# A change to a kernel

A Trainium2 kernel in raw Bass. Each change is traced through the code before it is run; then its result is given, and at the end why.

## The inputs

From the reference program:

~~~python
kernel_name = 'mk_early_fusion_d2_tok_img1024_r4_4190af'
~~~

The reference program's inputs, by name, type and shape:

~~~text
x: float32 [16, 3, 96, 96]
txt: float32 [16, 77, 256]
L0_tok_W: float32 [768, 256]
L0_tok_b: float32 [256]
L0_tok_cls_token: float32 [1, 1, 256]
L0_attn_Wqkv: float32 [256, 768]
L0_attn_bqkv: float32 [768]
L0_attn_Wproj: float32 [256, 256]
L0_attn_bproj: float32 [256]
L0_ffn_W1: float32 [8, 256, 1024]
L0_ffn_b1: float32 [8, 1024]
L0_ffn_W2: float32 [8, 1024, 256]
L0_ffn_b2: float32 [8, 256]
L0_ffn_Wr: float32 [256, 8]
L0_ffn_br: float32 [8]
L1_attn_qkv_w: float32 [256, 256]
L1_attn_temp: float32 [16, 1]
L1_attn_out_w: float32 [256, 256]
L1_attn_out_b: float32 [256]
L1_ffn_weight: float32 [256, 256]
L1_ffn_bias: float32 [256]
L1_ffn_so_conv_w: float32 [64, 4]
L1_ffn_so_conv_b: float32 [64]
L1_ffn_so_gamma: float32 [64]
L1_ffn_so_beta: float32 [64]
L1_ffn_so_lin_w: float32 [256, 64]
L1_ffn_so_lin_b: float32 [256]
L1_ffn_si_conv_w: float32 [64, 4]
L1_ffn_si_conv_b: float32 [64]
L1_ffn_si_gamma: float32 [64]
L1_ffn_si_beta: float32 [64]
L1_ffn_si_lin_w: float32 [256, 64]
L1_ffn_si_lin_b: float32 [256]
~~~

## The kernel

This version passes the check below. Parts that the changes do not touch are left out, as marked.

~~~python
from contextlib import ExitStack
import concourse.bass as bass
from concourse import mybir
F32 = mybir.dt.float32
BF16 = mybir.dt.bfloat16
ALU = mybir.AluOpType
ACT = mybir.ActivationFunctionType
AX = mybir.AxisListType
B = 16
T = 114
NP = 36
C = 256
KT = C // 128
PK = 768 // 128
GB = 4
G = B // GB
GT = GB * T
NH, HD = 16, 16
HQ = 4
NQ = NH // HQ
E = 8
HID = 1024
HT = HID // 128
EPS = 1e-5
TOPK = 32
NEG = -1.0e30
def early_fusion(nc: bass.Bass, patches, h_base, tok_w, wkv, wq, bkv, bq, wproj, bproj, mask4, ident,
                 w1, b1, w2, b2, wr, br, tssa_w, temp, head_of, head_to, out_w, out_b,
                 conv_col, conv_mask, conv_b, gamma, beta, lin_w, lin_b, ffn_w, ffn_bias, out):
    with ExitStack() as ctx:
        def sb(name, shape, dt=F32):
            return ctx.enter_context(nc.sbuf_tensor(name, shape, dt))
        def sem(name):
            return ctx.enter_context(nc.semaphore(name))
        bank = [ctx.enter_context(nc.psum_tensor(f"bank{i}", [128, 512], F32)) for i in range(8)]
        H = sb("h", [T, B, C])
        ID = sb("identity", [128, 128])
        EP = sb("eps", [128, 1])
        ONE = sb("ones_row", [1, 128])
        XN = sb("x_normed", [T, GB, C])
        XT = sb("x_normed_T", [128, KT, GT])
        ST = sb("ln_stats", [T, B, 6])
        MV = sb("ln_mean_var", [T, B, 2])
        SD = sb("ln_std", [T, B])
        RS = sb("ln_rstd", [T, B])
        h_loaded = sem("h_loaded")
# ... lines 47 to 62 left out
        with ExitStack() as p1:
            PT = p1.enter_context(nc.sbuf_tensor("patches_T", [128, GB // 2, PK, 128], F32))
            TW = p1.enter_context(nc.sbuf_tensor("tok_w", [128, PK, C], F32))
# ... lines 66 to 116 left out
        with ExitStack() as p2:
            def psb(name, shape, dt=F32):
                return p2.enter_context(nc.sbuf_tensor(name, shape, dt))
            WKV = psb("wkv", [128, KT, NH * 32])
            WQ = psb("wq", [128, KT, NH * 32])
            BKV = psb("bkv", [128, NH])
            BQ = psb("bq", [128, NH])
            WP = psb("wproj", [128, KT, C])
            BP = psb("bproj", [T, C])
            MF = psb("mask4_f", [T, GT])
            MK = psb("mask4", [T, GT], BF16)
            IB = psb("identity_bf", [128, 128], BF16)
            KV = psb("kv_T", [128, T * NH])
            Q = psb("q_T", [128, T * NH])
            VS = psb("v_rows", [T, NH, GB, 32])
            PR = psb("probs", [T, 2, GB, GT])
            PTR = psb("probs_T", [T, 2, GB, GT])
            MX = psb("row_max", [T, GB, HQ])
            YT = psb("y_T", [128, 2, GT])
            RD = psb("row_sum_recip", [T, HQ, GB])
            YN = psb("y_normed", [T, GB, C])
            YNT = psb("y_normed_T", [128, KT, GT])
# ... lines 139 to 145 left out
            y_in_psum, yT_ready, yrow_in_psum, y_normed, rd_made = (sem(n) for n in ("y_psum", "yT", "yrow_psum", "y_normed", "rd_made"))
# ... lines 147 to 344 left out
        with ExitStack() as p3:
            def psb(name, shape, dt=F32):
                return p3.enter_context(nc.sbuf_tensor(name, shape, dt))
            X2T = psb("moe_x_T", [128, KT, B * T])
            WG = psb("expert_weight", [T, E, B])
            W1 = psb("w1", [128, 2, KT, HID])
            W2 = psb("w2", [128, 2, HT, C])
            B1 = psb("b1", [128, 2, HT])
            WR = psb("wr", [128, KT, E])
            BR = psb("br", [E, 1])
            B2 = psb("b2", [E, C])
            LT = psb("logits_T", [E, GT])
            LG = psb("logits", [T, GB, E])
            M8 = psb("logits_sorted", [T, GB, E])
            KEEP = psb("kept", [T, GB, E])
            EX = psb("gate_exp", [T, GB, E])
            SM = psb("gate_sum", [T, GB])
            GT8 = psb("gates", [T, GB, E])
            GTT = psb("gates_T", [E, GT])
            HB = psb("hidden", [128, 4, GT])
            ld, wld = sem("router_loaded"), [sem(f"experts_loaded{i}") for i in range(2)]
            xn_ready, xnT_in_psum, xnT_ready = sem("m_xn"), sem("m_xnT_psum"), sem("m_xnT")
            lT_in_psum, lT_ready, l_in_psum = sem("lT_psum"), sem("lT"), sem("l_psum")
            gate, gate_exp, gT_in_psum, gT_ready = sem("gate"), sem("gate_exp_made"), sem("gT_psum"), sem("gT")
            bias_in_psum, bias_added = sem("b2_psum"), sem("b2_added")
            hid_in_psum, hid_ready, y_in_psum, y_added = (sem(n) for n in ("hid_psum", "hid", "moe_y_psum", "moe_added"))
            st_made = sem("m_stats_made")
            on_vector, on_scalar = finish_norm("ln2")
# ... lines 373 to 378 left out
            with nc.Block() as block:
                @block.sync
                def _(sp):
                    for dst, src in ((WR, wr), (BR, br), (B2, b2)):
                        sp.dma_start(dst[:], src).then_inc(ld, 16)
                    load_expert(sp, 0, 0)
                    load_expert(sp, 1, 1)
                @block.scalar
                def _(act):
                    on_scalar(act)
                    act.wait_ge(ld, 48)
                    with act.Fori(0, G) as g:
                        for k in range(KT):
                            act.wait_ge(xnT_in_psum, g * KT + k + 1)
                            act.activation(X2T[:, k, bass.ds(g * GT, GT)], bank[4 + k][:, 0:GT], ACT.Copy).then_inc(xnT_ready, 1)
                        act.wait_ge(lT_in_psum, g + 1)
                        act.activation(LT[:], bank[0][0:E, 0:GT], ACT.Identity, bias=BR[:]).then_inc(lT_ready, 1)
                        act.wait_ge(gate, g * 7 + 3)
                        act.activation(EX[:], EX[:], ACT.Exp).then_inc(gate_exp, 1)
                        act.wait_ge(gT_in_psum, g + 1)
                        act.activation(GTT[:], bank[2][0:E, 0:GT], ACT.Copy).then_inc(gT_ready, 1)
                @block.vector
                def _(dve):
                    on_vector(dve)
                    dve.sem_inc(bias_added, GB)
                    with dve.Fori(0, G) as g:
                        normalise(dve, g, xn_ready)
                        dve.wait_ge(l_in_psum, g + 1)
                        dve.tensor_copy(LG[:], bank[1][0:T, 0:GB * E].rearrange("p (b e) -> p b e", e=E)).then_inc(gate, 1)
                        after(dve, gate, g * 7 + 1)
                        for b in range(GB):
                            ins = dve.max(M8[:, b, :], LG[:, b, :])
                        ins.then_inc(gate, 1)
                        dve.wait_ge(gate, g * 7 + 2)
                        dve.tensor_tensor(KEEP[:], LG[:], M8[:, :, 1:2].to_broadcast([T, GB, E]), ALU.is_ge)
                        dve.tensor_tensor(EX[:], LG[:], M8[:, :, 0:1].to_broadcast([T, GB, E]), ALU.subtract).then_inc(gate, 1)
                        dve.wait_ge(gate_exp, g + 1)
                        dve.tensor_tensor(EX[:], EX[:], KEEP[:], ALU.mult).then_inc(gate, 1)
                        dve.wait_ge(gate, g * 7 + 4)
                        dve.tensor_reduce(SM[:], EX[:], AX.X, ALU.add).then_inc(gate, 1)
                        dve.wait_ge(gate, g * 7 + 5)
                        dve.reciprocal(SM[:], SM[:]).then_inc(gate, 1)
                        dve.wait_ge(gate, g * 7 + 6)
                        dve.tensor_tensor(WG[:, :, bass.ds(g * GB, GB)].rearrange("p e b -> p b e"), EX[:],
                                          SM[:].rearrange("p (b a) -> p b a", a=1).to_broadcast([T, GB, E]), ALU.mult)
                        dve.tensor_tensor(GT8[:], EX[:],
                                          SM[:].rearrange("p (b a) -> p b a", a=1).to_broadcast([T, GB, E]), ALU.mult).then_inc(gate, 1)
                        for j in range(GB):
                            b = g * GB + j
                            dve.wait_ge(bias_in_psum, g * GB + j + 1)
                            dve.tensor_tensor(row(H, b), bank[3 + 4 * (j % 2)][0:T, 0:C], row(H, b), ALU.add).then_inc(bias_added, 1)
                    dve.wait_ge(gate, 7 * G)
                    dve.wait_ge(bias_added, B + GB)
                @block.tensor
                def _(pe):
                    pe.wait_ge(ld, 48)
                    with pe.Fori(0, G) as g:
                        pe.wait_ge(xn_ready, g * GB + GB)
                        for k in range(KT):
                            for b in range(GB):
                                mm = pe.transpose(bank[4 + k][:, b * T:b * T + T], XN[:, b, k * 128:k * 128 + 128], ID[0:T, 0:T])
                            mm.then_inc(xnT_in_psum, 1)
                        pe.wait_ge(xnT_ready, g * KT + KT)
                        for k in range(KT):
                            mm = pe.matmul(bank[0][0:E, 0:GT], WR[:, k, :], X2T[:, k, bass.ds(g * GT, GT)], start=k == 0, stop=k == KT - 1)
                        mm.then_inc(lT_in_psum, 1)
                        after(pe, lT_ready, g + 1)
                        for b in range(GB):
                            mm = pe.transpose(bank[1][0:T, b * E:b * E + E], LT[:, b * T:b * T + T], ID[0:E, 0:E])
                        mm.then_inc(l_in_psum, 1)
                        pe.wait_ge(gate, g * 7 + 7)
                        for b in range(GB):
                            mm = pe.transpose(bank[2][0:E, b * T:b * T + T], GT8[:, b, :], ID[0:T, 0:T])
                        mm.then_inc(gT_in_psum, 1)
                        pe.wait_ge(gT_ready, g + 1)
                        for b in range(GB):
                            pe.wait_ge(bias_added, g * GB + b + GB - 1)
                            pe.matmul(bank[3 + 4 * (b % 2)][0:T, 0:C], GTT[:, b * T:b * T + T], B2[:, :], start=True, stop=True).then_inc(bias_in_psum, 1)
            with nc.Block() as block:
                @block.sync
                def _(sp):
                    with sp.Fori(1, E // 2) as p:
                        for s in range(2):
                            sp.wait_ge(y_in_psum, p * (2 * G * GB) + (s - 1) * G * GB)
                            load_expert(sp, p * 2 + s, s)
                @block.scalar
                def _(act):
                    act.sem_inc(hid_ready, 2)
                    with act.Fori(0, E // 2) as p:
                        for s in range(2):
                            with act.Fori(0, G) as g:
                                act.wait_ge(wld[s], p * 48 + 48)
                                u = p * (2 * G) + g + s * G
                                for i in range(HT):
                                    act.wait_ge(hid_in_psum, u * HT + i + 1)
                                    act.activation(HB[:, i % 4, :], bank[4 + i % 2][:, 0:GT], ACT.Gelu, bias=B1[:, s, i:i + 1]).then_inc(hid_ready, 1)
                @block.vector
                def _(dve):
                    dve.sem_inc(y_added, GB)
                    with dve.Fori(0, E // 2) as p:
                        for s in range(2):
                            with dve.Fori(0, G) as g:
                                u = p * (2 * G) + g + s * G
                                for j in range(GB):
                                    b = g * GB + j
                                    dve.wait_ge(y_in_psum, u * GB + j + 1)
                                    wge = WG[:, bass.ds(p * 2 + s, 1), bass.ds(b, 1)].rearrange("p a c -> p (a c)")
                                    dve.scalar_tensor_tensor(out=row(H, b), in0=bank[j][0:T, 0:C], scalar=wge,
                                                             in1=row(H, b), op0=ALU.mult, op1=ALU.add).then_inc(y_added, 1)
                    dve.wait_ge(y_added, E * B + GB)
                    for b in range(B):
                        dve.bn_stats(ST[:, b, :], H[:, b, :]).then_inc(st_made, 1)
                    dve.wait_ge(st_made, B)
                @block.tensor
                def _(pe):
                    with pe.Fori(0, E // 2) as p:
                        for s in range(2):
                            with pe.Fori(0, G) as g:
                                pe.wait_ge(wld[s], p * 48 + 48)
                                u = p * (2 * G) + g + s * G
                                def hidden(i):
                                    pe.wait_ge(hid_ready, u * HT + i + 1)
                                    for k in range(KT):
                                        mm = pe.matmul(bank[4 + i % 2][:, 0:GT], W1[:, s, k, i * 128:i * 128 + 128],
                                                       X2T[:, k, bass.ds(g * GT, GT)], start=k == 0, stop=k == KT - 1)
                                    mm.then_inc(hid_in_psum, 1)
                                hidden(0)
                                for i in range(HT):
                                    if i + 1 < HT:
                                        hidden(i + 1)
                                    pe.wait_ge(hid_ready, u * HT + i + 3)
                                    if i == 0:
                                        pe.wait_ge(y_added, u * GB + GB)
                                    for b in range(GB):
                                        mm = pe.matmul(bank[b][0:T, 0:C], HB[:, i % 4, b * T:b * T + T], W2[:, s, i, :],
                                                       start=i == 0, stop=i == HT - 1)
                                        if i == HT - 1:
                                            mm.then_inc(y_in_psum, 1)
        with ExitStack() as p4:
            def psb(name, shape, dt=F32):
                return p4.enter_context(nc.sbuf_tensor(name, shape, dt))
            AW = psb("tssa_w", [128, KT, C])
            OW = psb("out_w", [128, KT, C])
            OB = psb("out_b", [T, C])
            TM = psb("temp", [T, NH])
            HO = psb("head_of", [128, KT, NH])
            HTO = psb("head_to", [NH, KT, 128])
            WT = psb("w_T", [128, KT, GT])
            WSQ = psb("w_sq_T", [128, KT, GT])
            NS = psb("norm_sq", [128, KT, GB])
            RI = psb("head_of_scaled", [128, KT, GB, NH])
            SC = psb("tssa_score", [T, GB, NH])
            SX = psb("tssa_max", [T, GB])
            PI = psb("pi", [T, GB, NH])
            PIT = psb("pi_T", [NH, GT])
            AA = psb("pi_w_sq", [128, KT, GT])
            DOT = psb("dots", [128, KT, GB])
            SP_ = psb("pi_sum", [128, KT, GB])
            OT = psb("tssa_out_T", [128, KT, GT])
# ... lines 538 to 543 left out
            NC_ = 18
# ... lines 545 to 665 left out
        with ExitStack() as p5:
            def psb(name, shape, dt=F32):
                return p5.enter_context(nc.sbuf_tensor(name, shape, dt))
            CC = psb("conv_col", [128, KT, 2])
            CM = psb("conv_mask", [128, KT, 64])
            CWT = psb("conv_w", [128, KT, 128])
            CB = psb("conv_b", [128, 1])
            GA = psb("gamma", [128, 1])
            BE = psb("beta", [128, 1])
            LW = psb("lin_w", [128, C])
            LB = psb("lin_b", [1, 2 * C])
            FW = psb("ffn_w", [128, KT, C])
            FB = psb("ffn_bias", [T, C])
            XC = psb("gate_pre", [128, B * T])
            XA = psb("gate_act", [128, B * T])
            FU = psb("full", [T, B, C])
            X4 = psb("x_kept", [T, B, C])
            CST = psb("bn_stats", [128, G, 6])
            CMV = psb("bn_mean_var", [128, 2])
            CS = psb("bn_scale_bias", [128, 4])
# ... lines 686 to 764 left out
            NB = 2
            XAB = psb("gate_act_step", [128, NB, T])
            M8 = psb("top8", [T, NB, 2, 8])
            NM = psb("neg_max", [T, NB, 2])
            EE = psb("score_exp", [T, NB, 2, C])
            E8 = psb("top8_exp", [T, NB, 2, 8])
            REM = psb("score_rest", [T, NB, 2, C])
            SS = psb("score_sum", [T, NB, 2])
            XS = psb("x_sparse", [T, NB, C])
            OS = psb("out_sparse", [T, NB, C])
            XST = psb("x_sparse_T", [128, NB, KT, T])
            OO = psb("out_tile", [T, NB, C])
            xab, l_in_psum, m8, ee, top, xs_ready, xsT_in_psum, xsT, in_psum, oo, stored = (
                sem(n) for n in ("xab", "ffn_l_psum", "m8", "ee", "topk", "xs", "xsT_psum", "xsT", "in_psum", "oo", "stored"))
            NT = 10 * NB
# ... lines 780 to 879 left out
def _layout(i):
# ... lines 881 to 900 left out
    o["bkv"] = np.tile(np.concatenate([bb[1], bb[2]], -1).T, (GB, 1))
    o["bq"] = np.tile(np.concatenate([bb[0], np.zeros_like(bb[0])], -1).T, (GB, 1))
    o["wproj"] = kt(a["L0_attn_Wproj"])
    rep = lambda v: np.tile(v.reshape(1, -1), (T, 1))
    o["bproj"] = rep(a["L0_attn_bproj"])
    m = np.where(np.arange(T)[None, :] <= np.arange(T)[:, None], 0.0, NEG)
    o["mask4"] = np.tile(m, (1, HQ)).astype(f)
# ... lines 908 to 914 left out
    o["tssa_w"] = kt(a["L1_attn_qkv_w"].T)
# ... lines 916 to 931 left out
def kernel(**inputs):
# ... lines 933 to 937 left out
    args = {k: nc.dram_tensor(f"in_{k}", v.shape, _mybir.dt.from_np(v.dtype), kind="ExternalInput").ap() for k, v in arrays.items()}
    args["out"] = nc.dram_tensor("out", (B, T, C), F32, kind="ExternalOutput").ap()
# ... lines 940 to 943 left out
~~~

## The check

Each version is built for the chip and then run in the instruction-level simulator with its race detector on. The run must end, and the outputs must be finite and agree with the reference within bounds. A version can fail by a data race, a semaphore race, a deadlock, NaN or inf, wrong values, a read of memory that it has not written, or a refusal by the build. The simulator fills memory that was never written with NaN and refuses most reads of bytes that still belong to an earlier tile.

## Change 1, to the kernel above

~~~diff
--- before.py
+++ after.py
@@ -24,8 +24,15 @@
 EPS = 1e-5
 TOPK = 32
 NEG = -1.0e30
+I32 = mybir.dt.int32
+NBLK = -(-B * T // 128)
+ROW = C + E
+RAT = [0]
+for _w in (128, NBLK + 1, 1, 1, 1, E * B, E * B, T):
+    RAT.append(RAT[-1] + _w)
+RCOLS = RAT[-1]
 def early_fusion(nc: bass.Bass, patches, h_base, tok_w, wkv, wq, bkv, bq, wproj, bproj, mask4, ident,
-                 w1, b1, w2, b2, wr, br, tssa_w, temp, head_of, head_to, out_w, out_b,
+                 w1, b1, w2, b2, wr, br, route_consts, tssa_w, temp, head_of, head_to, out_w, out_b,
                  conv_col, conv_mask, conv_b, gamma, beta, lin_w, lin_b, ffn_w, ffn_bias, out):
     with ExitStack() as ctx:
         def sb(name, shape, dt=F32):
@@ -33,6 +40,8 @@
         def sem(name):
             return ctx.enter_context(nc.semaphore(name))
         bank = [ctx.enter_context(nc.psum_tensor(f"bank{i}", [128, 512], F32)) for i in range(8)]
+        x_rows = nc.dram_tensor("x_rows", (B * T + 128, ROW), F32, kind="Internal").ap()
+        h_rows = nc.dram_tensor("h_rows", (B * T + 128, C), F32, kind="Internal").ap()
         H = sb("h", [T, B, C])
         ID = sb("identity", [128, 128])
         EP = sb("eps", [128, 1])
@@ -345,175 +354,329 @@
         with ExitStack() as p3:
             def psb(name, shape, dt=F32):
                 return p3.enter_context(nc.sbuf_tensor(name, shape, dt))
-            X2T = psb("moe_x_T", [128, KT, B * T])
-            WG = psb("expert_weight", [T, E, B])
+            XG = psb("moe_rows", [T, B, ROW])
+            KEEPB = psb("kept_bf", [T, E, B], BF16)
             W1 = psb("w1", [128, 2, KT, HID])
             W2 = psb("w2", [128, 2, HT, C])
             B1 = psb("b1", [128, 2, HT])
-            WR = psb("wr", [128, KT, E])
-            BR = psb("br", [E, 1])
-            B2 = psb("b2", [E, C])
-            LT = psb("logits_T", [E, GT])
-            LG = psb("logits", [T, GB, E])
-            M8 = psb("logits_sorted", [T, GB, E])
-            KEEP = psb("kept", [T, GB, E])
-            EX = psb("gate_exp", [T, GB, E])
-            SM = psb("gate_sum", [T, GB])
-            GT8 = psb("gates", [T, GB, E])
-            GTT = psb("gates_T", [E, GT])
-            HB = psb("hidden", [128, 4, GT])
-            ld, wld = sem("router_loaded"), [sem(f"experts_loaded{i}") for i in range(2)]
-            xn_ready, xnT_in_psum, xnT_ready = sem("m_xn"), sem("m_xnT_psum"), sem("m_xnT")
-            lT_in_psum, lT_ready, l_in_psum = sem("lT_psum"), sem("lT"), sem("l_psum")
-            gate, gate_exp, gT_in_psum, gT_ready = sem("gate"), sem("gate_exp_made"), sem("gT_psum"), sem("gT")
-            bias_in_psum, bias_added = sem("b2_psum"), sem("b2_added")
-            hid_in_psum, hid_ready, y_in_psum, y_added = (sem(n) for n in ("hid_psum", "hid", "moe_y_psum", "moe_added"))
-            st_made = sem("m_stats_made")
-            on_vector, on_scalar = finish_norm("ln2")
+            RC = psb("route_consts", [128, RCOLS])
+            IDX = psb("token_of_slot", [128, E, NBLK], I32)
+            TB = psb("expert_counts", [1, 3 * E], I32)
+            iota1, thr, pidx, pad, negpad, bidx, reset, tri = (RC[:, a:b] for a, b in zip(RAT[:-1], RAT[1:]))
+            wld = [sem(f"experts_loaded{i}") for i in range(2)]
             def load_expert(sp, e, s):
                 for dst, src in ((W1[:, s], w1), (W2[:, s], w2), (B1[:, s], b1)):
                     src = src[e] if isinstance(e, int) else src[bass.ds(e, 1)]
                     if not isinstance(e, int):
                         src = src.rearrange("a p k n -> (a p) k n") if len(src.shape) == 4 else src.rearrange("a p k -> (a p) k")
                     sp.dma_start(dst, src).then_inc(wld[s], 16)
-            with nc.Block() as block:
-                @block.sync
-                def _(sp):
-                    for dst, src in ((WR, wr), (BR, br), (B2, b2)):
-                        sp.dma_start(dst[:], src).then_inc(ld, 16)
-                    load_expert(sp, 0, 0)
-                    load_expert(sp, 1, 1)
-                @block.scalar
-                def _(act):
-                    on_scalar(act)
-                    act.wait_ge(ld, 48)
-                    with act.Fori(0, G) as g:
-                        for k in range(KT):
-                            act.wait_ge(xnT_in_psum, g * KT + k + 1)
-                            act.activation(X2T[:, k, bass.ds(g * GT, GT)], bank[4 + k][:, 0:GT], ACT.Copy).then_inc(xnT_ready, 1)
-                        act.wait_ge(lT_in_psum, g + 1)
-                        act.activation(LT[:], bank[0][0:E, 0:GT], ACT.Identity, bias=BR[:]).then_inc(lT_ready, 1)
-                        act.wait_ge(gate, g * 7 + 3)
-                        act.activation(EX[:], EX[:], ACT.Exp).then_inc(gate_exp, 1)
-                        act.wait_ge(gT_in_psum, g + 1)
-                        act.activation(GTT[:], bank[2][0:E, 0:GT], ACT.Copy).then_inc(gT_ready, 1)
-                @block.vector
-                def _(dve):
-                    on_vector(dve)
-                    dve.sem_inc(bias_added, GB)
-                    with dve.Fori(0, G) as g:
-                        normalise(dve, g, xn_ready)
-                        dve.wait_ge(l_in_psum, g + 1)
-                        dve.tensor_copy(LG[:], bank[1][0:T, 0:GB * E].rearrange("p (b e) -> p b e", e=E)).then_inc(gate, 1)
-                        after(dve, gate, g * 7 + 1)
-                        for b in range(GB):
-                            ins = dve.max(M8[:, b, :], LG[:, b, :])
-                        ins.then_inc(gate, 1)
-                        dve.wait_ge(gate, g * 7 + 2)
-                        dve.tensor_tensor(KEEP[:], LG[:], M8[:, :, 1:2].to_broadcast([T, GB, E]), ALU.is_ge)
-                        dve.tensor_tensor(EX[:], LG[:], M8[:, :, 0:1].to_broadcast([T, GB, E]), ALU.subtract).then_inc(gate, 1)
-                        dve.wait_ge(gate_exp, g + 1)
-                        dve.tensor_tensor(EX[:], EX[:], KEEP[:], ALU.mult).then_inc(gate, 1)
-                        dve.wait_ge(gate, g * 7 + 4)
-                        dve.tensor_reduce(SM[:], EX[:], AX.X, ALU.add).then_inc(gate, 1)
-                        dve.wait_ge(gate, g * 7 + 5)
-                        dve.reciprocal(SM[:], SM[:]).then_inc(gate, 1)
-                        dve.wait_ge(gate, g * 7 + 6)
-                        dve.tensor_tensor(WG[:, :, bass.ds(g * GB, GB)].rearrange("p e b -> p b e"), EX[:],
-                                          SM[:].rearrange("p (b a) -> p b a", a=1).to_broadcast([T, GB, E]), ALU.mult)
-                        dve.tensor_tensor(GT8[:], EX[:],
-                                          SM[:].rearrange("p (b a) -> p b a", a=1).to_broadcast([T, GB, E]), ALU.mult).then_inc(gate, 1)
-                        for j in range(GB):
-                            b = g * GB + j
-                            dve.wait_ge(bias_in_psum, g * GB + j + 1)
-                            dve.tensor_tensor(row(H, b), bank[3 + 4 * (j % 2)][0:T, 0:C], row(H, b), ALU.add).then_inc(bias_added, 1)
-                    dve.wait_ge(gate, 7 * G)
-                    dve.wait_ge(bias_added, B + GB)
-                @block.tensor
-                def _(pe):
-                    pe.wait_ge(ld, 48)
-                    with pe.Fori(0, G) as g:
-                        pe.wait_ge(xn_ready, g * GB + GB)
-                        for k in range(KT):
+            with ExitStack() as p3a:
+                def psb(name, shape, dt=F32):
+                    return p3a.enter_context(nc.sbuf_tensor(name, shape, dt))
+                WR = psb("wr", [128, KT, E])
+                BR = psb("br", [E, 1])
+                B2 = psb("b2", [E, C])
+                LT = psb("logits_T", [E, GT])
+                LG = psb("logits", [T, GB, E])
+                M8 = psb("logits_sorted", [T, GB, E])
+                KEEP = psb("kept", [T, GB, E])
+                EX = psb("gate_exp", [T, GB, E])
+                SM = psb("gate_sum", [T, GB])
+                GT8 = psb("gates", [T, GB, E])
+                GTT = psb("gates_T", [E, GT])
+                ZR = psb("zero_rows", [128, ROW])
+                ld = sem("router_loaded")
+                xn_ready, xnT_in_psum, xnT_ready = sem("m_xn"), sem("m_xnT_psum"), sem("m_xnT")
+                lT_in_psum, lT_ready, l_in_psum = sem("lT_psum"), sem("lT"), sem("l_psum")
+                gate, gate_exp, gT_in_psum, gT_ready = sem("gate"), sem("gate_exp_made"), sem("gT_psum"), sem("gT")
+                bias_in_psum, bias_added = sem("b2_psum"), sem("b2_added")
+                x_copied, zeros_set, rows_stored = sem("x_copied"), sem("zeros_set"), sem("rows_stored")
+                on_vector, on_scalar = finish_norm("ln2")
+                with nc.Block() as block:
+                    @block.sync
+                    def _(sp):
+                        for dst, src in ((WR, wr), (BR, br), (B2, b2), (RC, route_consts)):
+                            sp.dma_start(dst[:], src).then_inc(ld, 16)
+                        load_expert(sp, 0, 0)
+                        load_expert(sp, 1, 1)
+                        sp.wait_ge(zeros_set, 1)
+                        sp.dma_start(x_rows[B * T:, :], ZR[:]).then_inc(rows_stored, 16)
+                        sp.dma_start(h_rows[B * T:, :], ZR[:, 0:C]).then_inc(rows_stored, 16)
+                        with sp.Fori(0, G) as g:
+                            four = bass.ds(g * GB, GB)
+                            sp.wait_ge(x_copied, g + 1)
+                            sp.wait_ge(gate, g * 7 + 7)
+                            sp.dma_start(x_rows[0:B * T, :].rearrange("(b t) c -> t b c", t=T)[:, four, :], XG[:, four, :]).then_inc(rows_stored, 16)
+                            sp.wait_ge(bias_added, g * GB + 2 * GB)
+                            sp.dma_start(h_rows[0:B * T, :].rearrange("(b t) c -> t b c", t=T)[:, four, :], H[:, four, :]).then_inc(rows_stored, 16)
+                        sp.wait_ge(rows_stored, 16 * (2 + 2 * G))
+                    @block.gpsimd
+                    def _(pool):
+                        pool.memset(ZR[:], 0.0).then_inc(zeros_set, 1)
+                        with pool.Fori(0, G) as g:
+                            after(pool, xn_ready, g * GB + GB)
+                            pool.tensor_copy(XG[:, bass.ds(g * GB, GB), 0:C], XN[:]).then_inc(x_copied, 1)
+                    @block.scalar
+                    def _(act):
+                        on_scalar(act)
+                        act.wait_ge(ld, 64)
+                        with act.Fori(0, G) as g:
+                            for k in range(KT):
+                                act.wait_ge(xnT_in_psum, g * KT + k + 1)
+                                act.activation(XT[:, k, :], bank[4 + k][:, 0:GT], ACT.Copy).then_inc(xnT_ready, 1)
+                            act.wait_ge(lT_in_psum, g + 1)
+                            act.activation(LT[:], bank[0][0:E, 0:GT], ACT.Identity, bias=BR[:]).then_inc(lT_ready, 1)
+                            act.wait_ge(gate, g * 7 + 3)
+                            act.activation(EX[:], EX[:], ACT.Exp).then_inc(gate_exp, 1)
+                            act.wait_ge(gT_in_psum, g + 1)
+                            act.activation(GTT[:], bank[2][0:E, 0:GT], ACT.Copy).then_inc(gT_ready, 1)
+                    @block.vector
+                    def _(dve):
+                        on_vector(dve)
+                        dve.sem_inc(bias_added, GB)
+                        with dve.Fori(0, G) as g:
+                            four = bass.ds(g * GB, GB)
+                            normalise(dve, g, xn_ready)
+                            dve.wait_ge(l_in_psum, g + 1)
+                            dve.tensor_copy(LG[:], bank[1][0:T, 0:GB * E].rearrange("p (b e) -> p b e", e=E)).then_inc(gate, 1)
+                            after(dve, gate, g * 7 + 1)
                             for b in range(GB):
-                                mm = pe.transpose(bank[4 + k][:, b * T:b * T + T], XN[:, b, k * 128:k * 128 + 128], ID[0:T, 0:T])
-                            mm.then_inc(xnT_in_psum, 1)
-                        pe.wait_ge(xnT_ready, g * KT + KT)
-                        for k in range(KT):
-                            mm = pe.matmul(bank[0][0:E, 0:GT], WR[:, k, :], X2T[:, k, bass.ds(g * GT, GT)], start=k == 0, stop=k == KT - 1)
-                        mm.then_inc(lT_in_psum, 1)
-                        after(pe, lT_ready, g + 1)
-                        for b in range(GB):
-                            mm = pe.transpose(bank[1][0:T, b * E:b * E + E], LT[:, b * T:b * T + T], ID[0:E, 0:E])
-                        mm.then_inc(l_in_psum, 1)
-                        pe.wait_ge(gate, g * 7 + 7)
-                        for b in range(GB):
-                            mm = pe.transpose(bank[2][0:E, b * T:b * T + T], GT8[:, b, :], ID[0:T, 0:T])
-                        mm.then_inc(gT_in_psum, 1)
-                        pe.wait_ge(gT_ready, g + 1)
-                        for b in range(GB):
-                            pe.wait_ge(bias_added, g * GB + b + GB - 1)
-                            pe.matmul(bank[3 + 4 * (b % 2)][0:T, 0:C], GTT[:, b * T:b * T + T], B2[:, :], start=True, stop=True).then_inc(bias_in_psum, 1)
-            with nc.Block() as block:
-                @block.sync
-                def _(sp):
-                    with sp.Fori(1, E // 2) as p:
+                                ins = dve.max(M8[:, b, :], LG[:, b, :])
+                            ins.then_inc(gate, 1)
+                            dve.wait_ge(gate, g * 7 + 2)
+                            second = M8[:, :, 1:2].to_broadcast([T, GB, E])
+                            dve.tensor_tensor(KEEPB[:, :, four].rearrange("p e b -> p b e"), LG[:], second, ALU.is_ge)
+                            dve.tensor_tensor(KEEP[:], LG[:], second, ALU.is_ge)
+                            dve.tensor_tensor(EX[:], LG[:], M8[:, :, 0:1].to_broadcast([T, GB, E]), ALU.subtract).then_inc(gate, 1)
+                            dve.wait_ge(gate_exp, g + 1)
+                            dve.tensor_tensor(EX[:], EX[:], KEEP[:], ALU.mult).then_inc(gate, 1)
+                            dve.wait_ge(gate, g * 7 + 4)
+                            dve.tensor_reduce(SM[:], EX[:], AX.X, ALU.add).then_inc(gate, 1)
+                            dve.wait_ge(gate, g * 7 + 5)
+                            dve.reciprocal(SM[:], SM[:]).then_inc(gate, 1)
+                            dve.wait_ge(gate, g * 7 + 6)
+                            inv = SM[:].rearrange("p (b a) -> p b a", a=1).to_broadcast([T, GB, E])
+                            dve.tensor_tensor(XG[:, four, C:C + E], EX[:], inv, ALU.mult)
+                            dve.tensor_tensor(GT8[:], EX[:], inv, ALU.mult).then_inc(gate, 1)
+                            for j in range(GB):
+                                b = g * GB + j
+                                dve.wait_ge(bias_in_psum, g * GB + j + 1)
+                                dve.tensor_tensor(row(H, b), bank[3 + 4 * (j % 2)][0:T, 0:C], row(H, b), ALU.add).then_inc(bias_added, 1)
+                            dve.wait_ge(x_copied, g + 1)
+                        dve.wait_ge(gate, 7 * G)
+                        dve.wait_ge(bias_added, B + GB)
+                    @block.tensor
+                    def _(pe):
+                        pe.wait_ge(ld, 64)
+                        with pe.Fori(0, G) as g:
+                            pe.wait_ge(xn_ready, g * GB + GB)
+                            for k in range(KT):
+                                for b in range(GB):
+                                    mm = pe.transpose(bank[4 + k][:, b * T:b * T + T], XN[:, b, k * 128:k * 128 + 128], ID[0:T, 0:T])
+                                mm.then_inc(xnT_in_psum, 1)
+                            pe.wait_ge(xnT_ready, g * KT + KT)
+                            for k in range(KT):
+                                mm = pe.matmul(bank[0][0:E, 0:GT], WR[:, k, :], XT[:, k, :], start=k == 0, stop=k == KT - 1)
+                            mm.then_inc(lT_in_psum, 1)
+                            after(pe, lT_ready, g + 1)
+                            for b in range(GB):
+                                mm = pe.transpose(bank[1][0:T, b * E:b * E + E], LT[:, b * T:b * T + T], ID[0:E, 0:E])
+                            mm.then_inc(l_in_psum, 1)
+                            pe.wait_ge(gate, g * 7 + 7)
+                            for b in range(GB):
+                                mm = pe.transpose(bank[2][0:E, b * T:b * T + T], GT8[:, b, :], ID[0:T, 0:T])
+                            mm.then_inc(gT_in_psum, 1)
+                            pe.wait_ge(gT_ready, g + 1)
+                            for b in range(GB):
+                                pe.wait_ge(bias_added, g * GB + b + GB - 1)
+                                pe.matmul(bank[3 + 4 * (b % 2)][0:T, 0:C], GTT[:, b * T:b * T + T], B2[:, :], start=True, stop=True).then_inc(bias_in_psum, 1)
+            with ExitStack() as p3b:
+                def psb(name, shape, dt=F32):
+                    return p3b.enter_context(nc.sbuf_tensor(name, shape, dt))
+                TRI = psb("before", [T, T], BF16)
+                ONES = psb("ones_bf", [T, 128], BF16)
+                CN = psb("count", [T, E * B])
+                INC = psb("count_incl", [T, E * B])
+                P1 = psb("place", [T, E * B])
+                GE = psb("place_ge", [T, E * B, NBLK + 1], BF16)
+                HI = psb("place_block", [T, E * B])
+                LO = psb("place_lane", [T, E * B])
+                OH = psb("block_onehot", [T, E * B, 3, NBLK], BF16)
+                OL = psb("lane_onehot", [T, 2, B, 128], BF16)
+                LS = psb("slot_sums", [128, E, 3, NBLK])
+                IDF = psb("slot_token", [128, E, NBLK])
+                PF = psb("slot_pad", [128, E, NBLK])
+                NGE = psb("block_used", [1, E, NBLK])
+                TF = psb("counts_f", [1, 3 * E])
+                chain, count_in_psum, lane_made, list_in_psum = sem("list_chain"), sem("count_psum"), sem("lane_made"), sem("list_psum")
+                with nc.Block() as block:
+                    @block.tensor
+                    def _(pe):
+                        pe.wait_ge(chain, 2)
+                        keep = KEEPB[:].rearrange("p e b -> p (e b)")
+                        pe.matmul(bank[0][0:T, 0:E * B], TRI[:], keep, start=True, stop=True)
+                        pe.matmul(bank[1][:, 0:E * B], ONES[:], keep, start=True, stop=True).then_inc(count_in_psum, 1)
+                        for e in range(E):
+                            pe.wait_ge(lane_made, e + 1)
+                            for b in range(B):
+                                mm = pe.matmul(bank[2][:, e * 3 * NBLK:(e + 1) * 3 * NBLK], OL[:, e % 2, b, :],
+                                               OH[:, e * B + b].rearrange("p k j -> p (k j)"), start=b == 0, stop=b == B - 1)
+                            mm.then_inc(list_in_psum, 1)
+                    @block.vector
+                    def _(dve):
+                        n = [0]
+                        def link(ins):
+                            n[0] += 1
+                            ins.then_inc(chain, 1)
+                            dve.wait_ge(chain, n[0])
+                        def last(t, k):
+                            return t.rearrange("p (n a) -> p n a", a=1).to_broadcast([t.shape[0], t.shape[1], k])
+                        def mid(t, k):
+                            return t.rearrange("p (a n) -> p a n", a=1).to_broadcast([t.shape[0], k, t.shape[1]])
+                        link(dve.tensor_copy(TRI[:], tri[0:T]))
+                        link(dve.memset(ONES[:], 1.0))
+                        dve.wait_ge(count_in_psum, 1)
+                        link(dve.tensor_copy(CN[:], bank[1][0:T, 0:E * B]))
+                        link(dve.tensor_tensor_scan(INC[:], reset[0:T], CN[:], 0.0, ALU.mult, ALU.add))
+                        link(dve.tensor_tensor(P1[:], bank[0][0:T, 0:E * B], CN[:], ALU.subtract))
+                        link(dve.tensor_tensor(P1[:], P1[:], INC[:], ALU.add))
+                        link(dve.scalar_tensor_tensor(out=P1[:], in0=P1[:], scalar=1.0, in1=KEEPB[:].rearrange("p e b -> p (e b)"), op0=ALU.add, op1=ALU.mult))
+                        link(dve.tensor_tensor(GE[:], last(P1[:], NBLK + 1), mid(thr[0:T], E * B), ALU.is_ge))
+                        link(dve.tensor_reduce(HI[:], GE[:, :, 1:NBLK + 1], AX.X, ALU.add))
+                        link(dve.scalar_tensor_tensor(out=LO[:], in0=HI[:], scalar=-128.0, in1=P1[:], op0=ALU.mult, op1=ALU.add))
+                        link(dve.tensor_tensor(OH[:, :, 0, :], GE[:, :, 0:NBLK], GE[:, :, 1:NBLK + 1], ALU.subtract))
+                        link(dve.tensor_scalar(OH[:, :, 1, :], OH[:, :, 0, :], pidx[0:T], None, ALU.mult))
+                        link(dve.tensor_tensor(OH[:, :, 2, :], OH[:, :, 0, :], last(bidx[0:T], NBLK), ALU.mult))
+                        for e in range(E):
+                            if e >= 2:
+                                dve.wait_ge(list_in_psum, e - 1)
+                            dve.tensor_tensor(OL[:, e % 2], mid(iota1[0:T], B), last(LO[:, e * B:e * B + B], 128), ALU.is_equal).then_inc(lane_made, 1)
+                        tokens, ahead, upto = TF[:, 0:E], TF[:, E:2 * E], TF[:, 2 * E:]
+                        link(dve.tensor_copy(tokens, INC[0:1, B - 1::B]))
+                        link(dve.tensor_tensor(NGE[:], last(tokens, NBLK), mid(thr[0:1, 0:NBLK], E), ALU.is_ge))
+                        link(dve.tensor_reduce(ahead, NGE[:], AX.X, ALU.add))
+                        link(dve.tensor_tensor_scan(upto, reset[0:1, 1:1 + E], ahead, 0.0, ALU.mult, ALU.add))
+                        link(dve.tensor_tensor(ahead, upto, ahead, ALU.subtract))
+                        link(dve.tensor_copy(TB[:], TF[:]))
+                        dve.wait_ge(list_in_psum, E)
+                        link(dve.tensor_copy(LS[:].rearrange("p e k j -> p (e k j)"), bank[2][:, 0:E * 3 * NBLK]))
+                        link(dve.scalar_tensor_tensor(out=IDF[:], in0=LS[:, :, 2, :], scalar=float(T), in1=LS[:, :, 1, :], op0=ALU.mult, op1=ALU.add))
+                        link(dve.tensor_scalar(PF[:], LS[:, :, 0, :], negpad, pad, ALU.mult, ALU.add))
+                        link(dve.tensor_tensor(IDX[:], IDF[:], PF[:], ALU.add))
+            with ExitStack() as p3c:
+                def psb(name, shape, dt=F32):
+                    return p3c.enter_context(nc.sbuf_tensor(name, shape, dt))
+                IG = psb("gather_tokens", [128, 1], I32)
+                IS = psb("scatter_tokens", [128, 1], I32)
+                GX = psb("gathered", [128, ROW])
+                GXT = psb("gathered_T", [128, KT, 128])
+                GW = psb("gathered_weight", [128, 1])
+                HB = psb("hidden", [128, HT, 128])
+                YW = psb("weighted", [128, C])
+                (idx_copied, gathered, weight_copied, xT_in_psum, xT_ready, hid_in_psum, hid_ready, y_in_psum, y_scaled, scattered, h_loaded2, st_made) = (
+                    sem(f"moe_{n}") for n in ("idx_copied", "gathered", "weight_copied", "xT_psum", "xT", "hid_psum", "hid", "y_psum", "y_scaled", "scattered", "h_loaded", "stats_made"))
+                def blocks(eng, body):
+                    with eng.Fori(0, E // 2) as p:
                         for s in range(2):
-                            sp.wait_ge(y_in_psum, p * (2 * G * GB) + (s - 1) * G * GB)
-                            load_expert(sp, p * 2 + s, s)
-                @block.scalar
-                def _(act):
-                    act.sem_inc(hid_ready, 2)
-                    with act.Fori(0, E // 2) as p:
-                        for s in range(2):
-                            with act.Fori(0, G) as g:
-                                act.wait_ge(wld[s], p * 48 + 48)
-                                u = p * (2 * G) + g + s * G
-                                for i in range(HT):
-                                    act.wait_ge(hid_in_psum, u * HT + i + 1)
-                                    act.activation(HB[:, i % 4, :], bank[4 + i % 2][:, 0:GT], ACT.Gelu, bias=B1[:, s, i:i + 1]).then_inc(hid_ready, 1)
-                @block.vector
-                def _(dve):
-                    dve.sem_inc(y_added, GB)
-                    with dve.Fori(0, E // 2) as p:
-                        for s in range(2):
-                            with dve.Fori(0, G) as g:
-                                u = p * (2 * G) + g + s * G
-                                for j in range(GB):
-                                    b = g * GB + j
-                                    dve.wait_ge(y_in_psum, u * GB + j + 1)
-                                    wge = WG[:, bass.ds(p * 2 + s, 1), bass.ds(b, 1)].rearrange("p a c -> p (a c)")
-                                    dve.scalar_tensor_tensor(out=row(H, b), in0=bank[j][0:T, 0:C], scalar=wge,
-                                                             in1=row(H, b), op0=ALU.mult, op1=ALU.add).then_inc(y_added, 1)
-                    dve.wait_ge(y_added, E * B + GB)
-                    for b in range(B):
-                        dve.bn_stats(ST[:, b, :], H[:, b, :]).then_inc(st_made, 1)
-                    dve.wait_ge(st_made, B)
-                @block.tensor
-                def _(pe):
-                    with pe.Fori(0, E // 2) as p:
-                        for s in range(2):
-                            with pe.Fori(0, G) as g:
-                                pe.wait_ge(wld[s], p * 48 + 48)
-                                u = p * (2 * G) + g + s * G
-                                def hidden(i):
-                                    pe.wait_ge(hid_ready, u * HT + i + 1)
-                                    for k in range(KT):
-                                        mm = pe.matmul(bank[4 + i % 2][:, 0:GT], W1[:, s, k, i * 128:i * 128 + 128],
-                                                       X2T[:, k, bass.ds(g * GT, GT)], start=k == 0, stop=k == KT - 1)
-                                    mm.then_inc(hid_in_psum, 1)
-                                hidden(0)
-                                for i in range(HT):
-                                    if i + 1 < HT:
-                                        hidden(i + 1)
-                                    pe.wait_ge(hid_ready, u * HT + i + 3)
-                                    if i == 0:
-                                        pe.wait_ge(y_added, u * GB + GB)
-                                    for b in range(GB):
-                                        mm = pe.matmul(bank[b][0:T, 0:C], HB[:, i % 4, b * T:b * T + T], W2[:, s, i, :],
-                                                       start=i == 0, stop=i == HT - 1)
-                                        if i == HT - 1:
-                                            mm.then_inc(y_in_psum, 1)
+                            e = p * 2 + s
+                            tokens = eng.value_load(TB[0:1, bass.ds(e, 1)], min_val=0, max_val=B * T)
+                            ahead = eng.value_load(TB[0:1, bass.ds(e + E, 1)], min_val=0, max_val=E * NBLK)
+                            with eng.Fori(0, NBLK) as j:
+                                with eng.If(tokens > j * 128):
+                                    body(ahead + j, e, s, j, p)
+                with nc.Block() as block:
+                    @block.sync
+                    def _(sp):
+                        with sp.Fori(1, E // 2) as p:
+                            for s in range(2):
+                                done = sp.value_load(TB[0:1, bass.ds(p * 2 + s + 2 * E - 2, 1)], min_val=0, max_val=E * NBLK)
+                                sp.wait_ge(y_in_psum, done + 1)
+                                load_expert(sp, p * 2 + s, s)
+                        sp.wait_ge(y_scaled, 1)
+                        total = sp.value_load(TB[0:1, 3 * E - 1:3 * E], min_val=1, max_val=E * NBLK)
+                        sp.wait_ge(scattered, total * 16 + 32)
+                        for g in range(G):
+                            sp.dma_start(H[:, g * GB:g * GB + GB, :], h_rows[g * GT:g * GT + GT, :].rearrange("(b t) c -> t b c", t=T)).then_inc(h_loaded2, 16)
+                    @block.gpsimd
+                    def _(pool):
+                        def add_block(u):
+                            pool.wait_ge(y_scaled, u + 1)
+                            pool.indirect_dma_start(h_rows, bass.IndirectOffsetOnAxis(ap=IS[:], axis=0), YW[:], None, compute_op=ALU.add).then_inc(scattered, 16)
+                        pool.tensor_copy(IS[:], RC[:, RAT[3]:RAT[3] + 1])
+                        pool.tensor_copy(IG[:], RC[:, RAT[3]:RAT[3] + 1]).then_inc(idx_copied, 1)
+                        pool.wait_ge(idx_copied, 1)
+                        add_block(0)
+                        def body(u, e, s, j, p):
+                            pool.wait_ge(scattered, u * 16 + 16)
+                            pool.wait_ge(idx_copied, u * 2 + 1)
+                            pool.tensor_copy(IS[:], IG[:]).then_inc(idx_copied, 1)
+                            pool.wait_ge(idx_copied, u * 2 + 2)
+                            pool.wait_ge(xT_in_psum, u + 1)
+                            pool.wait_ge(weight_copied, u + 1)
+                            pool.tensor_copy(IG[:], IDX[:].rearrange("p e j -> p (e j)")[:, bass.ds(e * NBLK + j, 1)]).then_inc(idx_copied, 1)
+                            pool.wait_ge(idx_copied, u * 2 + 3)
+                            pool.indirect_dma_start(GX[:], None, x_rows, bass.IndirectOffsetOnAxis(ap=IG[:], axis=0)).then_inc(gathered, 16)
+                            add_block(u)
+                        blocks(pool, body)
+                        total = pool.value_load(TB[0:1, 3 * E - 1:3 * E], min_val=1, max_val=E * NBLK)
+                        pool.wait_ge(scattered, total * 16 + 16)
+                        pool.wait_ge(idx_copied, total * 2 + 1)
+                        pool.tensor_copy(IS[:], IG[:]).then_inc(idx_copied, 1)
+                        pool.wait_ge(idx_copied, total * 2 + 2)
+                        add_block(total)
+                    @block.scalar
+                    def _(act):
+                        act.sem_inc(hid_ready, GB)
+                        def body(u, e, s, j, p):
+                            act.wait_ge(wld[s], p * 48 + 48)
+                            for i in range(HT):
+                                act.wait_ge(hid_in_psum, u * HT + i + 1)
+                                at = 128 * (i // 4)
+                                act.activation(HB[:, i, :], bank[i % 4][:, at:at + 128], ACT.Gelu, bias=B1[:, s, i:i + 1]).then_inc(hid_ready, 1)
+                        blocks(act, body)
+                    @block.vector
+                    def _(dve):
+                        dve.sem_inc(weight_copied, 1)
+                        dve.memset(YW[:], 0.0).then_inc(y_scaled, 1)
+                        def body(u, e, s, j, p):
+                            dve.wait_ge(y_scaled, u + 1)
+                            dve.wait_ge(gathered, u * 16 + 16)
+                            dve.tensor_copy(GW[:], GX[:, bass.ds(e + C, 1)]).then_inc(weight_copied, 1)
+                            dve.wait_ge(xT_in_psum, u + 2)
+                            dve.tensor_copy(GXT[:].rearrange("p k t -> p (k t)"), bank[4][:, 0:KT * 128]).then_inc(xT_ready, 1)
+                            dve.wait_ge(weight_copied, u + 2)
+                            dve.wait_ge(scattered, u * 16 + 32)
+                            dve.wait_ge(y_in_psum, u + 2)
+                            dve.tensor_scalar(YW[:], bank[5][:, 0:C], GW[:], None, ALU.mult).then_inc(y_scaled, 1)
+                        blocks(dve, body)
+                        for g in range(G):
+                            dve.wait_ge(h_loaded2, 16 * g + 16)
+                            for b in range(g * GB, g * GB + GB):
+                                dve.bn_stats(ST[:, b, :], H[:, b, :]).then_inc(st_made, 1)
+                        dve.wait_ge(st_made, B)
+                    @block.tensor
+                    def _(pe):
+                        pe.sem_inc(xT_in_psum, 1)
+                        pe.sem_inc(y_in_psum, 1)
+                        def body(u, e, s, j, p):
+                            pe.wait_ge(gathered, u * 16 + 16)
+                            for k in range(KT):
+                                mm = pe.transpose(bank[4][:, k * 128:k * 128 + 128], GX[:, k * 128:k * 128 + 128], ID[:, :])
+                            mm.then_inc(xT_in_psum, 1)
+                            pe.wait_ge(wld[s], p * 48 + 48)
+                            pe.wait_ge(xT_ready, u + 1)
+                            for i in range(HT):
+                                pe.wait_ge(hid_ready, u * HT + i + 1)
+                                at = 128 * (i // 4)
+                                for k in range(KT):
+                                    mm = pe.matmul(bank[i % 4][:, at:at + 128], W1[:, s, k, i * 128:i * 128 + 128], GXT[:, k, :], start=k == 0, stop=k == KT - 1)
+                                mm.then_inc(hid_in_psum, 1)
+                            pe.wait_ge(y_scaled, u + 1)
+                            for i in range(HT):
+                                pe.wait_ge(hid_ready, u * HT + i + 1 + GB)
+                                mm = pe.matmul(bank[5][:, 0:C], HB[:, i, :], W2[:, s, i, :], start=i == 0, stop=i == HT - 1)
+                            mm.then_inc(y_in_psum, 1)
+                        blocks(pe, body)
         with ExitStack() as p4:
             def psb(name, shape, dt=F32):
                 return p4.enter_context(nc.sbuf_tensor(name, shape, dt))
@@ -912,6 +1075,11 @@
     o["b2"] = a["L0_ffn_b2"]
     o["wr"] = kt(a["L0_ffn_Wr"])
     o["br"] = a["L0_ffn_br"].reshape(E, 1)
+    lane = np.arange(128.0)
+    parts = [np.tile(lane + 1, (128, 1)), np.tile(128.0 * np.arange(NBLK + 1) + 1, (128, 1)), lane[:, None],
+             B * T + lane[:, None], -B * T - lane[:, None], np.tile(np.arange(float(B)), (128, E)),
+             np.tile(np.arange(B) > 0, (128, E)), lane[:, None] < np.arange(T)]
+    o["route_consts"] = np.concatenate([v.astype(f) for v in parts], 1)
     o["tssa_w"] = kt(a["L1_attn_qkv_w"].T)
     o["temp"] = rep(a["L1_attn_temp"])
     ho = np.repeat(np.eye(NH, dtype=f), HD, axis=0)
~~~

### Trace

1. The diff in order.
- Constants: NBLK = 15, ROW = 264, RAT = 0,128,144,145,146,147,275,403,517. New DRAM `x_rows`, `h_rows` of 1952 rows.
- p3: X2T and WG go; XG, KEEPB, RC, IDX, TB arrive.
- p3a (router): XT replaces X2T; a Pool copy, zero rows and stores to DRAM; sems `x_copied`, `zeros_set`, `rows_stored`.
- p3b (slot lists): banks 0 to 2; sems `chain`, `count_in_psum`, `lane_made`, `list_in_psum`.
- p3c (experts by block): gather, transpose in bank 4, hidden in banks 0 to 3, y in bank 5, scatter-add, reload of H; twelve sems.
- Host: `route_consts`.

2. Host widths are 128+16+1+1+1+128+128+114 = 517, equal to RCOLS. `RAT[3]` = 145 is the pad column, B*T+lane, as the Pool copies expect. RC is waited with `ld` 64 by ScalarE and TensorE before the first block ends, and its first readers are in later blocks. Agrees.

3. p3a buffers. Can `normalise` of group 1 overwrite XN under the Pool copy? `dve.wait_ge(x_copied, g + 1)` ends each trip. XT group 1 is written after `xnT_in_psum` 3, which TensorE posts after its group 0 router matmuls, and matmuls complete in program order. The stores: XG waits `x_copied` g+1 and `gate` 7g+7, whose increment follows the XG weight write on VectorE's FIFO. H waits `bias_added` 4g+8: g=0 gives 8 = 4 seed + 4, g=3 gives 20 = 4+16. The final `rows_stored` wait is 16*(2+8) = 160, the full total. Closed. The bodies of `normalise`, `finish_norm` and `after` are left out and not guessed.

4. p3b arithmetic. TRI[q,t] = q<t gives an exclusive count in a column. The scan restarts at b=0, so INC-CN counts earlier b. P1 becomes 1-based, or 0 when not kept. P1=128: GE[0]=1, GE[1]=0 since thr[1]=129, HI=0, LO=128, which iota1 holds. P1=129: HI=1, LO=1. pidx up to 113 and bidx up to 15 are exact in bf16. IDF = b*114+t matches the `(b t)` rows. An empty slot gets 0 + pad; a used one pad-pad = 0. All indices are within 0..1951.

5. p3b counts and sync. `INC[0:1, B-1::B]` has 8 entries. `reset[0:1, 1:9]` covers b=1..8, all ones, so `upto` is an inclusive sum and `ahead` exclusive. Bank 2 uses 8*45 = 360 columns. Does the start flag of expert 1 harm expert 0? It clears bits, not data, and group 0 is already closed (the Trainium skill's PSUM page). OL slot 0 for e=2 waits `list_in_psum` 1, after expert 0. VectorE waits each `link`. `tensor_tensor` on bank 0 has one PSUM input. GpSimd touches no PSUM. Legal.

6. p3c Pool trips. Start: IS, IG = pad, `idx_copied` 1; the first add leaves `scattered` 16. u=0: wait 16, IS copy gives 2, IG copy gives 3, gather 16, add of zeros to pad rows leaves 32. u=1: wait 32 and 3, IS takes block 0's tokens, IG block 1's; the add waits `y_scaled` 2 and leaves 48. VectorE writes YW for u=0 only after `scattered` 32, for u=1 after 48. Last: wait 16*total+16, add, 16*total+32, which is what sync waits for. Each accumulate starts only after the previous one is complete, and the rows inside one scatter are distinct.

7. Can gather u overwrite GX or IG in use? It needs `xT_in_psum` u+1 and `weight_copied` u+1. With seeds of 1 these mean block u-1 was transposed and its weight copied, so gather u-1 had landed too. GW is rewritten after `y_scaled` u+1, the scaling of u-1. Closed.

8. Hidden banks. Seed 4. u=0, i=4 writes bank 0 and waits `hid_ready` 5, so activation 0 is complete. u=1, i=0 waits 9: five activations, 0 to 4, so bank 0 is free. i=7 of u=0 waits 8, activation 3 done, bank 3 free. The y matmul i waits 8u+i+5, activation i done. Bank 5 waits `y_scaled` u+1. HB[0] of u=1 is written after a hidden matmul that follows block 0's y matmuls. No collision.

9. Expert reload. For e=2, `done` = TB[16] = upto[0]; `y_in_psum` of done+1 (seed 1) means expert 0 is finished, so its weights are free. That rests on every expert having a block, which also makes load p-1 waited for; 3648 kept entries over 8 experts make that likely.

10. Reload of H. Sync issues, with nothing between:
`for g in range(G): sp.dma_start(H[:, g * GB:g * GB + GB, :], h_rows[...]).then_inc(h_loaded2, 16)`.
VectorE does `dve.wait_ge(h_loaded2, 16 * g + 16)` and then `bn_stats` on the four rows of group g. Does 16 mean that group 0 has landed? Four DMAs are in flight on one semaphore, and each posts up to 16 separate increments, from engines that finish independently. With 114 partitions outermost on both sides, k is the largest divisor of 114 up to 16, namely 6. On HWDGE the sequencer writes the other 10 at once for each DMA. Two DMAs issued give 20 with no data landed, so the wait at 16 passes; four give 40, so the wait at 32 passes too. The Trainium skill's DMA page says exactly this of two DMAs sharing one semaphore: an intermediate multiple of 16 does not tell which has landed.

11. Does another line order it? Sync has no wait between the four starts; VectorE has only `h_loaded2` before each read. Only g=3, at 64, is sound. The waits at 16, 32 and 48 can each be met by increments of a later group's DMA. Other shared DMA semaphores in the diff (`ld` 64, `rows_stored` 160, `wld` 48 per load) are waited at full totals; `scattered` and `gathered` have one DMA in flight. This place alone differs.

12. Weighing. The list arithmetic, the block pipeline and the scatters close. The one fault found is the `h_loaded2` wait that different DMAs' increments can satisfy, with a read of H behind it. The semaphore itself is the ambiguous thing, so a semaphore race is the likeliest report, ahead of a data race on H. The doubt left is whether the detector takes DMAs of one queue as completing in order; if so the version would pass.

Verdict before the run: it fails with a semaphore race (chance of passing: 42 in 100).

### Result

The version failed with a semaphore race.

~~~text
SemaphoreRace: DVE (I-2607) waits for semaphore $173 moe_h_loaded >= 16, which can be met by SP (I-2064) (incremented it to 16) and also by SP (I-2067) (incremented it to 64): on hardware the wait may pass after either.
~~~

## Trying a fix

Step 10 found it: `moe_h_loaded` is `h_loaded2`, VectorE's wait at 16 is group 0's, and I-2064 and I-2067 fit sync's first and fourth loads. The repair is to count all four completions, 64, before any `bn_stats`; no other printed DMA wait repeats the slip.

~~~diff
--- before.py
+++ after.py
@@ -650,6 +650,6 @@
                             dve.tensor_scalar(YW[:], bank[5][:, 0:C], GW[:], None, ALU.mult).then_inc(y_scaled, 1)
                         blocks(dve, body)
+                        dve.wait_ge(h_loaded2, 16 * G)
                         for g in range(G):
-                            dve.wait_ge(h_loaded2, 16 * g + 16)
                             for b in range(g * GB, g * GB + GB):
                                 dve.bn_stats(ST[:, b, :], H[:, b, :]).then_inc(st_made, 1)
~~~

The four loads add exactly 64 and nothing else raises `h_loaded2`, so a wait at 64 passes only when all of H has landed. Sync's loads do not wait on VectorE's statistics, so no deadlock arises, and `st_made` still reaches 16. No space or semaphore is added. The remaining risk is a fault hidden behind this stop, such as wrong values from the routed rows or a race in a left-out later phase; the traced arithmetic makes that small. Chance of passing: 88 in 100.

The patched version passed the check.

The pass confirms that one wait at 64 before the first `bn_stats` removes the reported race; the patched version was not run on a chip. It cures the fault with more order than needed: group 0's statistics no longer overlap the loads of groups 1 to 3. One semaphore per load would keep that overlap. An expert without a block would leave two loads of one `W1` slot unordered, a separate place to mend.

## Why change 1 failed

The deciding rule is on the Trainium skill's DMA page: a DMA's increments come from engines that finish independently, so two DMAs in flight on one semaphore can fill each other's count. Before the change H stayed in SBUF; VectorE updated it itself and waited `y_added` at `E * B + GB` before `bn_stats`, with no reload. On a chip `bn_stats` could read stale H (not run).

The trace in hindsight. The forecast of the trace was right. Step 10 decided it, with step 11 showing that no other line orders the loads. The result settles the doubt of step 12: the checker does not treat DMAs issued one after another from SP as completing in order. Step 9 rested on a likelihood, that every expert has a block. The patched version passed without a further wait there, for the inputs of the check; no run shows what an expert without a block would do. Step 3 left `normalise`, `finish_norm` and `after` unjudged, since their bodies are left out.

To carry over. When several DMAs can be in flight on one semaphore, check every wait below their full total. Such a wait shows that its own DMAs have landed only if each increment that it does not count is ordered after the wait, or after the increments that it counts. A semaphore per DMA, a wait between the starts, or a wait for the full total removes the doubt.
